# A change to a kernel

A Trainium2 kernel in raw Bass. Each change is traced through the code before it is run; then its result is given, and at the end why.

## The inputs

The reference program's inputs, by name, type and shape:

~~~text
x: float32 [8, 56, 512]
ctx_4096: float32 [8, 1500, 512]
mask_BxSxS2_ff0: float32 [8, 56, 1500]
g_xattn: float32 [1]
g_ffn: float32 [1]
L0_xattn_wq: float32 [512, 4096]
L0_xattn_wk: float32 [512, 1024]
L0_xattn_wv: float32 [512, 1024]
L0_xattn_wo: float32 [4096, 512]
L0_ffn_A: float32 [4, 16, 512]
L0_ffn_B: float32 [4, 512, 16]
L0_ffn_Wr: float32 [4, 512]
~~~

## The kernel

This version passes the check below. Parts that the changes do not touch are left out, as marked.

~~~python
from contextlib import ExitStack
import numpy as np
import concourse.bass as bass
from concourse import mybir
from concourse.alu_op_type import AluOpType as ALU
ACT = mybir.ActivationFunctionType
F32 = mybir.dt.float32
F32R = mybir.dt.float32r
AX_X = mybir.AxisListType.X
P = 128
B, SQ, D = 8, 56, 512
SK = 1500
HKV, REP, DH = 8, 4, 128
DC = D // P
HALF = DH // 2
TOK = B * SQ
ROWS = 2 * SQ
NTT = TOK // ROWS
HALVES = REP // 2
GQ = REP * SQ
GW = REP * DH
ST = 125
NT = SK // ST
SC = 500
NC = SK // SC
CT = SC // ST
PAIR = 2 * DH
VT = NT // 2
PT = NT // 2
STAGE_TILES = NT // 2
HEAD_TILES = REP * TOK // D
STAGE_RING = STAGE_TILES + HEAD_TILES
BANK = 512
RING = 2
PT_SLOTS = 3
EXPERTS, RANK = 4, 16
ER = EXPERTS * RANK
# ... lines 38 to 40 left out
PASSES = ((0, 0), (1, 0), (0, 1))
V_AHEAD = 4
V_REST = VT - V_AHEAD
SCORES = HALVES * NC
K_ITEMS = HKV * NC
SV_ITEMS = HKV * SCORES + (HKV // 2) * VT
T_ITEMS = HKV * PT + NT
PE_STEP = {
    "even": ("K00 S0 S1 K01 K02 S2 S3 K03 K10 S4 S5 K11 K12 K13 V40 K20 T0 T1 K21 V41 K22 T2 K23 PV0 V50 T3 PV1 T4 "
             "V51 PV2 T5 PV3 PV4 PV5"),
    "odd": ("S0 S1 K00 K01 S2 S3 K02 K03 S4 S5 K10 K11 K12 K13 K20 K21 T0 K22 T1 K23 T2 PV0 V00 T3 V01 PV1 PV2 V10 "
# ... lines 52 to 58 stand in the diff
ACT_STEP = {
    "even": "exp0 swap0 exp1 swap1 Q K0 T0 T1 V4 T2 swap2 T3 T4 V5 T5 K1 K2 out",
# ... lines 61 to 67 stand in the diff
    "even": ("mask0 mask1 mask2 mask3 max0 mask4 mask5 max1 cos0 sin0 rot0 cos1 T0 T1 sin1 rot1 norm T2 Q V4 inv cos2 T3 "
             "sin2 T4 rot2 V5 T5 out"),
    "odd": ("mask0 mask1 mask2 max0 mask3 mask4 mask5 max1 norm cos0 sin0 inv T0 rot0 T1 T2 cos1 V0 sin1 rot1 T3 T4 Q V1 "
# ... lines 71 to 81 stand in the diff
        digits = word[len(what):]
        numbers = tuple(int(x) for x in digits) if what in ("K", "V") else (int(digits),) if digits else (0,)
        yield what, numbers
def t_fills(table, kind):
    return [(what, n) for what, (n, *_) in tasks(table[kind]) if what in ("C", "T")]
# ... lines 87 to 92 stand in the diff
def k_item(b, g, c=0):
    return b * K_ITEMS + g * NC + c
def sv_item(b, g, i=0):
    return b * SV_ITEMS + (V_AHEAD + (g // 2) * (2 * SCORES + VT) + (g % 2) * (SCORES + V_REST) + i)
def v_fill(g, m):
    return m - (0 if g % 2 else V_AHEAD)
def t_item(b, g, j, last):
    return b * T_ITEMS + (NT + g * PT + t_place(step_kind(g, last), "T", j))
def c_item(b, m):
    return b * T_ITEMS + (NT + (HKV - 1) * PT + t_place("turn", "C", m))
def wait_apart(eng, sem, value, passed):
    eng.wait_ge(sem, value)
    eng.sem_inc(passed, 1)
class Shared:
    def __init__(self, nc, ctx):
        def sb(name, shape, dt=F32):
            return ctx.enter_context(nc.sbuf_tensor(name, shape, dt))
        def sem(name):
            return ctx.enter_context(nc.semaphore(name))
        self.ident = sb("ident", [P, P])
        self.w = [[sb(f"{n}_{h}", [P, DC, HKV * DH], F32R) for h in ("hi", "lo")] for n in ("wk", "wv")]
        self.stage = sb("stage", [P, STAGE_TILES, D])
        self.w_stage = [self.stage[:, n * (STAGE_TILES // 2):n * (STAGE_TILES // 2) + 2, :].rearrange("p t d -> p (t d)") for n in range(2)]
        self.tables = sb("k_tables", [P, 2, SK])
        self.mask_t = sb("mask_t", [ROWS, SK])
# ... lines 118 to 129 stand in the diff
        self.wo_loaded = [sem(f"wo_loaded{i}") for i in range(2)]
        self.attn_hi, self.attn_lo, self.wo_hi, self.wo_lo = (
            sem(n) for n in ("attn_hi_ready", "attn_lo_ready", "wo_hi_ready", "wo_lo_ready"))
    def output_operands(self, context_halves):
        heads = dict(u=2, h=REP)
        self.attn_s = [half[:, :, :].rearrange("p c s -> p (c s)")[:, 0:2 * REP * TOK].rearrange(
            "p (u h b s) -> p u h b s", b=B, **heads) for half in context_halves]
        self.wo_s = [half[:, :, :].rearrange("p c n -> p (c n)").rearrange("p (u h n) -> p u h n", **heads)
# ... lines 138 to 145 stand in the diff
    slot = m % STAGE_RING
    sp.dma_start(shared.c_slots[slot], ctx_v[bass.ds(b, 1), m].rearrange("b p d -> p (b d)")).then_inc(shared.stage_loaded[slot], 16)
def load_mask(sp, shared, mask, b):
    for r in range(2):
        sp.dma_start(shared.mask_t[r * SQ:(r + 1) * SQ, :],
                     mask[bass.ds(b, 1)].rearrange("b s n -> (b s) n")).then_inc(shared.mask_loaded, 16)
# ... lines 152 to 157 stand in the diff
def query_part(nc, ctx, shared, x, wq, wk, wv, ctx_in, mask, q_cos, q_sin, k_cos, k_sin, q_dram):
    ident, w = shared.ident, shared.w
    w_hi, w_lo, q_stored = shared.w_hi, shared.w_lo, shared.q_stored
    def sb(name, shape, dt=F32):
        return ctx.enter_context(nc.sbuf_tensor(name, shape, dt))
    def sem(name):
        return ctx.enter_context(nc.semaphore(name))
# ... lines 165 to 171 left out
    xT = [sb(f"xT_{n}", [P, DC, TOK], F32R) for n in ("hi", "lo")]
    wq_raw = sb("wq_raw", [P, 2, DC, GW])
    wq_s = [sb(f"wq_{n}", [P, 2, DC, GW], F32R) for n in ("hi", "lo")]
    cos_t = sb("q_cos_t", [P, SQ])
# ... lines 176 to 182 stand in the diff
    wq_loaded = [sem(f"wq_loaded{i}") for i in range(2)]
    wq_first = [sem(f"wq_first{h}") for h in range(REP)]
# ... lines 185 to 191 left out
        sem(n) for n in ("q_ready", "q_free", "q_swapped", "q_sined", "q_cosined", "q_rotated"))
# ... lines 193 to 195 left out
    pairs = HKV // 2
    heads2 = 2 * REP
    block = ctx.enter_context(nc.Block())
    @block.sync
    def _(sp):
# ... lines 201 to 205 left out
        for t in range(NTT):
            sp.dma_start(x_tok[:, t, :], x_v[:, t]).then_inc(x_loaded[t], 16)
        for h in range(REP):
# ... lines 209 to 215 left out
        def two_groups(i, last):
            for u in range(2):
                if not last:
                    sp.wait_ge(wq_hi, i * 2 + (u + 1))
                    wait_apart(sp, wq_lo, i * 2 + (u + 1), sp_passed)
                    src = wq_v[:, :, bass.ds(i * (2 * GW) + (2 + u) * GW, GW)]
                    sp.dma_start(wq_raw[:, u], src).then_inc(wq_loaded[u], 16)
                sp.wait_ge(w_lo, i * 2 + (u + 1))
                if not last:
                    sp.dma_start(shared.w_stage[u],
                                 w_v[u][bass.ds(i + 1, 1)].rearrange("c p n -> p (c n)")).then_inc(shared.w_loaded[u], 16)
                else:
                    for m in range(u * (STAGE_TILES // 2), (u + 1) * (STAGE_TILES // 2)):
                        load_context(nc, sp, shared, context_views(ctx_in), 0, m)
        sp.wait_ge(first_lo, REP)
        with sp.Fori(0, pairs - 1) as i:
            two_groups(i, False)
        for n, table in enumerate((k_cos, k_sin)):
            sp.dma_start(shared.tables[:, n], table).then_inc(shared.tables_loaded, 16)
        load_mask(sp, shared, mask, 0)
        two_groups(pairs - 1, True)
        sp.wait_ge(q_stored[0], 16 * (pairs + 1))
    @block.gpsimd
    def _(pool):
# ... lines 240 to 246 left out
        def two_groups(i, last):
            for u in range(2):
                if not (last and u == 1):
                    wq_low(i * 2 + (u + 1), 1 - u)
                pool.wait_ge(w_hi, i * 2 + (u + 1))
                nc.gpsimd.tensor_tensor(w[u][1][:, bass.ds(i, 1), :], shared.w_stage[u][:, None, :],
                                        f32(w[u][0][:, bass.ds(i, 1), :]), ALU.subtract).then_inc(w_lo, 1)
# ... lines 254 to 262 left out
    def _(act):
# ... lines 264 to 268 left out
        for c in range(DC):
# ... lines 270 to 273 left out
            nc.scalar.activation(xT[0][:, c, :], xT_banks[:, c, 0:TOK], ACT.Copy).then_inc(xT_hi, 1)
        def two_groups(i, first, last):
            for u in range(2):
                if not (last and u == 1):
                    split_wq(i * 2 + (u + 1), 1 - u)
                act.wait_ge(shared.w_loaded[u], i * 16 + 16)
                nc.scalar.activation(w[u][0][:, bass.ds(i, 1), :], shared.w_stage[u][:, None, :],
                                     ACT.Copy).then_inc(w_hi, 1)
                for hh in range(REP):
                    act.wait_ge(q_ready, i * heads2 + (u * REP + hh + 1))
                    act.wait_ge(q_sined, i * heads2 + (u * REP + hh + 1))
                    for lo in range(2):
                        nc.scalar.activation(xT_banks[lo * HALF:(lo + 1) * HALF, hh, 0:TOK],
                                             q_banks[(1 - lo) * HALF:(2 - lo) * HALF, hh, 0:TOK], ACT.Copy).then_inc(q_swapped, 1)
                    if hh == 1 and not (first and u == 0):
                        store_group(i * 2 + (u - 1), 1 - u)
        def store_group(n, u):
            act.wait_ge(q_rotated, (n + 1) * REP)
# ... lines 292 to 299 left out
    def _(pe):
        pe.wait_ge(ident_ready, 1)
        for c in range(DC):
            for t in range(NTT):
                if c == 0:
                    pe.wait_ge(xn_ready, t + 1)
                mm = nc.tensor.transpose(xT_banks[:, c, t * ROWS:(t + 1) * ROWS], xn[:, t, c * P:(c + 1) * P],
                                         ident[0:ROWS, 0:ROWS])
            mm.then_inc(xT_banked, 1)
        def two_groups(i):
            for u in range(2):
                pe.wait_ge(wq_lo, i * 2 + (u + 1))
                for hh in range(REP):
                    pe.wait_ge(q_free, i * heads2 + (u * REP + hh + 1))
                    if u == 0:
                        pe.wait_ge(first_lo, hh + 1)
                    for c in range(DC):
                        if u == 0 and hh == 0:
                            pe.wait_ge(xT_lo, c + 1)
                        for n, (a, m) in enumerate(PASSES):
                            mm = nc.tensor.matmul(q_banks[:, hh, 0:TOK], wq_s[a][:, u, c, hh * DH:(hh + 1) * DH],
                                                  xT[m][:, c, :], start=(c == 0 and n == 0),
                                                  stop=(c == DC - 1 and n == len(PASSES) - 1))
                    mm.then_inc(q_ready, 1)
        with pe.Fori(0, pairs) as i:
            two_groups(i)
    @block.vector
    def _(dve):
        dve.sem_inc(q_free, REP)
        dve.sem_inc(q_sined, REP)
        for t in range(NTT):
            dve.wait_ge(x_loaded[t], 16)
# ... lines 332 to 343 left out
        for c in range(DC):
            dve.wait_ge(xT_hi, c + 1)
            nc.vector.tensor_tensor(xT[1][:, c, :], xT_banks[:, c, 0:TOK], f32(xT[0][:, c, :]),
                                    ALU.subtract).then_inc(xT_lo, 1)
        dve.wait_ge(tables_loaded, 32)
        cos_b = cos_t[:, None, :].broadcast_to([P, B, SQ])
        sin_b = sin_t[:, None, :].broadcast_to([P, B, SQ])
        def two_groups(i):
            for u in range(2):
                dve.wait_ge(q_stored[u], i * 16 + 16)
                for hh in range(REP):
                    n = u * REP + hh
                    s = hh % 2
                    bank = q_banks[:, hh, 0:TOK].rearrange("p (b s) -> p b s", b=B)
                    dve.wait_ge(q_swapped, i * (2 * heads2) + 2 * (n + 1))
                    nc.vector.tensor_tensor(q_sine[:, s], xT_banks[:, hh, 0:TOK].rearrange("p (b s) -> p b s", b=B),
                                            sin_b, ALU.mult).then_inc(q_sined, 1)
                    nc.vector.tensor_tensor(bank, bank, cos_b, ALU.mult).then_inc(q_cosined, 1)
                    dve.wait_ge(q_sined, i * heads2 + (REP + n + 1))
                    dve.wait_ge(q_cosined, i * heads2 + (n + 1))
                    nc.vector.tensor_tensor(q_rot[u][:, :, hh, :], bank, q_sine[:, s], ALU.add).then_inc(q_rotated, 1)
                    dve.wait_ge(q_rotated, i * heads2 + (n + 1))
                    dve.sem_inc(q_free, 1)
        with dve.Fori(0, pairs) as i:
            two_groups(i)
def attention_part(nc, ctx, shared, cT, ctx_in, mask, wo, q_dram, inv_dram, attn_dram):
    ident, stage, w, tables, mask_t = shared.ident, shared.stage, shared.w, shared.tables, shared.mask_t
    stage_loaded, attn, attn_stored = shared.stage_loaded, shared.attn, shared.attn_stored
    def sb(name, shape, dt=F32):
        return ctx.enter_context(nc.sbuf_tensor(name, shape, dt))
    def ps(name, n):
        return ctx.enter_context(nc.psum_tensor(name, [P, n, BANK], F32))
    def sem(name):
        return ctx.enter_context(nc.semaphore(name))
    def halves(name, shape):
        return [sb(f"{name}_{h}", shape, F32R) for h in ("hi", "lo")]
# ... lines 380 to 386 left out
    chunk_max = sb("chunk_max", [ROWS, HALVES, NC])
    neg_max = sb("neg_max", [ROWS, HALVES])
    row_sum = sb("row_sum", [ROWS, HALVES])
    inv_sum = sb("inv_sum", [ROWS, HALVES])
# ... lines 391 to 397 stand in the diff
    k_ready, k_swapped, k_free, k_sined, k_rotated, k_hi, k_lo = (
        sem(n) for n in ("k_ready", "k_swapped", "k_free", "k_sined", "k_rotated", "k_hi_ready", "k_lo_ready"))
# ... lines 400 to 406 left out
    steps2 = HKV // 2
# ... lines 408 to 413 left out
    block = ctx.enter_context(nc.Block())
    @block.sync
    def _(sp):
        def load_q(b, g):
            sp.dma_start(q_raw[:, g % 2], q_dram[g, :, bass.ds(b, 1)].rearrange("p b n -> p (b n)")).then_inc(q_loaded[g % 2], 16)
        for s in range(2):
            sp.sem_inc(attn_stored[s], 16)
# ... lines 421 to 428 left out
        def store_attn(b, g):
            wait_apart(sp, attn_ready, b * HKV + (g + 1), sp_passed)
            u = (g - 1) % 2
            sp.dma_start(attn_dram[(g - 1) % HKV, :, bass.ds(b + (g > 0), 1)].rearrange("p b n -> p (b n)"), attn[:, u]).then_inc(attn_stored[u], 16)
        def batch(b, last):
            if not last:
                wait_apart(sp, t_ready, t_item(b, 0, 0, last) + 1, sp_passed)
            for g in range(HKV):
                if g == HKV - 1 and not last:
                    for m in range(STAGE_RING, NT):
                        wait_apart(sp, t_ready, c_item(b, m - STAGE_RING) + 1, sp_passed)
                        load_context(nc, sp, shared, ctx_v, b + 1, m)
                    wait_apart(sp, sv_free, RING + sv_item(b, g, SCORES), sp_passed)
                    load_mask(sp, shared, mask, b + 1)
# ... lines 443 to 453 stand in the diff
                    sp.dma_start(inv_dram[g].rearrange("h r -> r h"), inv_sum[:, :]).then_inc(inv_stored, 16)
                wait_apart(sp, inv_stored, b * (16 * HKV) + 16 * (g + 1), sp_passed)
                sp.dma_start(inv_b[:, :], inv_dram[g:g + 1].rearrange("g h r -> g (h r)").broadcast_to([P, GQ])).then_inc(inv_loaded, 16)
                if g + 2 < HKV or not last:
                    wait_apart(sp, q_lo, b * HKV + (g + 1), sp_passed)
# ... lines 459 to 464 stand in the diff
        sp.sem_inc(inv_loaded, 16)
# ... lines 466 to 471 stand in the diff
        def k_low(item, s, c):
            pool.wait_ge(k_hi, item + 1)
            nc.gpsimd.tensor_tensor(k[1][:, c * SC:(c + 1) * SC], k_rot[:, s], f32(k[0][:, c * SC:(c + 1) * SC]),
                                    ALU.subtract).then_inc(k_lo, 1)
        for c in range(NC):
            k_low(k_item(0, 0, c), c % 2, c)
# ... lines 478 to 488 stand in the diff
        def k_exchange(item, s):
            act.wait_ge(k_ready, item + 1)
            if not isinstance(item, int) or item >= 2:
                act.wait_ge(k_rotated, item - 1)
            for lo in range(2):
                nc.scalar.activation(k_swap[lo * HALF:(lo + 1) * HALF, s],
                                     k_banks[(1 - lo) * HALF:(2 - lo) * HALF, s, 0:SC], ACT.Copy).then_inc(k_swapped, 1)
# ... lines 496 to 498 left out
        def c_high(item, s, m):
            act.wait_ge(t_ready, item + 1)
            nc.scalar.activation(cT[0][:, :, m * ST:(m + 1) * ST],
                                 t_banks[:, s, 0:DC * ST].rearrange("p (c s) -> p c s", c=DC), ACT.Copy).then_inc(t_hi, 1)
        def q_high(b, g):
            n = g % 2
            act.wait_ge(q_loaded[n], b * (16 * steps2) + 16 * (g // 2 + 1))
            nc.scalar.activation(q[0][:, :], q_raw[:, n], ACT.Copy).then_inc(q_hi, 1)
        def v_high(item, m):
            act.wait_ge(sv_ready, item + 1)
            nc.scalar.activation(v[0][:, 2 * m:2 * m + 2, :],
                                 sv_banks[0:ST, m % 2, :].rearrange("p (t n) -> p t n", t=2), ACT.Copy).then_inc(v_hi, 1)
        for what, (n, *_) in tasks(ACT_STEP["first"]):
            if what == "Q":
# ... lines 513 to 518 left out
                k_high(n, n % 2, n)
            if what == "V":
                v_high(n, n)
# ... lines 522 to 528 stand in the diff
                if what == "exp":
                    act.wait_ge(max_ready, b * (HKV * HALVES) + (g * HALVES + n + 1))
                    nc.scalar.activation(prob[n][:, :], prob[n][:, :], ACT.Exp, bias=neg_max[:, n:n + 1],
                                         accum_out=row_sum[:, n:n + 1]).then_inc(p_ready, 1)
                if what == "Q":
# ... lines 534 to 536 left out
                if what == "K":
                    k_high(kn + n, s, n)
                if what == "out":
# ... lines 540 to 548 stand in the diff
                    c_high(c_item(b, n), t_bank, n)
                if what == "T":
                    act.wait_ge(t_ready, t_item(b, g, n, last) + 1)
                    nc.scalar.activation(pT[:, n % PT_SLOTS, :, 0, :],
                                         t_banks[0:ST, t_bank, 0:2 * GQ].rearrange("p (t n) -> p t n", t=2),
                                         ACT.Copy).then_inc(t_hi, 1)
        with act.Fori(0, B - 1) as b:
            for g in range(HKV):
                step(b, g, False)
        for g in range(HKV):
            step(B - 1, g, True)
    @block.tensor
    def _(pe):
        def k_part(item, s, g, c, d, context_item):
            if d == 0:
                pe.wait_ge(k_free, item + 1)
                if context_item is not None:
                    pe.wait_ge(t_free, context_item + (RING + 1))
            for n, (a, m) in enumerate(PASSES):
                mm = nc.tensor.matmul(k_banks[:, s, 0:SC], w[0][a][:, d, g * DH:(g + 1) * DH],
                                      cT[m][:, d, c * SC:(c + 1) * SC], start=(d == 0 and n == 0),
                                      stop=(d == DC - 1 and n == len(PASSES) - 1))
            if d == DC - 1:
                mm.then_inc(k_ready, 1)
        def v_part(item, g, m, t, context_item):
            if t == 0:
                pe.wait_ge(sv_free, item + 1)
            if context_item is not None:
                pe.wait_ge(t_free, context_item + (RING + 1))
            tile = 2 * m + t
            for d in range(DC):
                for n, (a, mv) in enumerate(PASSES):
                    mm = nc.tensor.matmul(sv_banks[0:ST, m % 2, t * PAIR:(t + 1) * PAIR],
                                          cT[a][:, d, tile * ST:(tile + 1) * ST], w[1][mv][:, d, g * DH:g * DH + PAIR],
                                          start=(d == 0 and n == 0), stop=(d == DC - 1 and n == len(PASSES) - 1))
            if t == 1:
                mm.then_inc(sv_ready, 1)
        def c_transposes(b, item, s, m):
            pe.wait_ge(t_free, item + 1)
            c_stage_ready(pe, b, m)
            for d in range(DC):
                mm = nc.tensor.transpose(t_banks[:, s, d * ST:(d + 1) * ST], c_tile(m)[:, d * P:(d + 1) * P],
                                         ident[0:ST, 0:ST])
            mm.then_inc(t_ready, 1)
        def scores(b, g, i):
            h, c = divmod(i, NC)
            if i == 0:
                pe.wait_ge(q_lo, b * HKV + (g + 1))
            pe.wait_ge(sv_free, sv_item(b, g, i) + 1)
            if h == 0:
                pe.wait_ge(k_lo, k_item(b, g, c) + 1)
            for n, (a, m) in enumerate(PASSES):
                mm = nc.tensor.matmul(sv_banks[0:ROWS, i % 2, 0:SC], q[a][:, h * ROWS:(h + 1) * ROWS],
                                      k[m][:, c * SC:(c + 1) * SC], start=(n == 0), stop=(n == len(PASSES) - 1))
            mm.then_inc(sv_ready, 1)
        def transposes(b, g, s, j, last):
            pe.wait_ge(t_free, t_item(b, g, j, last) + 1)
            if j == 0:
                pe.wait_ge(p_ready, b * (HKV * HALVES) + (g + 1) * HALVES)
            for t in range(2):
                for h in range(HALVES):
                    col = t * GQ + h * ROWS
                    mm = nc.tensor.transpose(t_banks[0:ST, s, col:col + ROWS],
                                             prob[h][:, (2 * j + t) * ST:(2 * j + t + 1) * ST], ident[0:ROWS, 0:ROWS])
            mm.then_inc(t_ready, 1)
        def weigh(b, g, j, last):
            if j == 0:
                pe.wait_ge(o_free, b * HKV + (g + 1))
            pe.wait_ge(t_free, t_item(b, g, j, last) + (RING + 1))
            if g % 2 == 0 and j >= V_AHEAD:
                pe.wait_ge(sv_free, sv_item(b, g, SCORES + v_fill(g, j)) + (RING + 1))
            for t in range(2):
                first, final = j == 0 and t == 0, j == PT - 1 and t == 1
                for a in ((1, 0) if final else (0, 1)):
                    probs = pT[:, j % PT_SLOTS, t].rearrange("p h n -> p (h n)")[:, 0:(2 - a) * GQ]
                    mm = nc.tensor.matmul(o_banks[:, g % 2, 0:(2 - a) * GQ],
                                          v[a][:, 2 * j + t, (g % 2) * DH:(g % 2 + 1) * DH], probs,
                                          start=(first and a == 0), stop=(final and a == 0), skip_group_check=True)
            if j == PT - 1:
                mm.then_inc(o_ready, 1)
        for what, n in tasks(PE_STEP["first"]):
# ... lines 630 to 635 left out
        def step(b, g, last):
            kind = step_kind(g, last)
            turn = kind == "turn"
            for what, n in tasks(PE_STEP[kind]):
                if what in ("C", "T"):
                    t_bank = t_place(kind, what, *n) % 2
                if what == "S":
                    scores(b, g, *n)
                if what == "K":
                    k_part(k_item(b, g + 1, n[0]), ((g + 1) * NC + n[0]) % 2, (g + 1) % HKV, *n,
                           c_item(b, (n[0] + 1) * CT - 1) if turn else None)
                if what == "V":
                    v_part(sv_item(b, g, SCORES + v_fill(g, n[0])), (g + g % 2) % HKV, *n,
                           c_item(b, 2 * n[0] + n[1]) if turn else None)
                if what == "C":
                    c_transposes(b + 1, c_item(b, *n), t_bank, *n)
                if what == "T":
# ... lines 653 to 658 stand in the diff
        for g in range(HKV):
            step(B - 1, g, True)
    @block.vector
    def _(dve):
        for ring in (k_free, sv_free, t_free, o_free):
            dve.sem_inc(ring, RING)
# ... lines 665 to 667 left out
        def k_cos_part(item, s, c):
# ... lines 669 to 671 left out
            nc.vector.tensor_tensor(k_rot[:, s], k_banks[:, s, 0:SC], tables[:, 0, c * SC:(c + 1) * SC],
                                    ALU.mult).then_inc(k_free, 1)
        def k_sin_part(s, c):
            nc.vector.tensor_tensor(k_swap[:, s], k_swap[:, s], tables[:, 1, c * SC:(c + 1) * SC],
                                    ALU.mult).then_inc(k_sined, 1)
        def k_rotate(item, s):
            dve.wait_ge(k_free, item + (RING + 1))
            dve.wait_ge(k_sined, item + 1)
            nc.vector.tensor_tensor(k_rot[:, s], k_rot[:, s], k_swap[:, s], ALU.add).then_inc(k_rotated, 1)
        def c_low(item, s, m):
            dve.wait_ge(t_hi, item + 1)
            dst = slice(m * ST, (m + 1) * ST)
            nc.vector.tensor_tensor(cT[1][:, :, dst], t_banks[:, s, 0:DC * ST].rearrange("p (c s) -> p c s", c=DC),
# ... lines 685 to 688 left out
        def v_low(item, m):
            dve.wait_ge(v_hi, item + 1)
            nc.vector.tensor_tensor(v[1][:, 2 * m:2 * m + 2, :], sv_banks[0:ST, m % 2, :].rearrange("p (t n) -> p t n", t=2),
                                    f32(v[0][:, 2 * m:2 * m + 2, :]), ALU.subtract).then_inc(sv_free, 1)
        dve.wait_ge(shared.tables_loaded, 32)
        for what, (n, *_) in tasks(DVE_STEP["first"]):
            if what == "Q":
# ... lines 696 to 706 left out
        def normalise(b, g):
            dve.wait_ge(o_free, b * HKV + (RING + g))
            dve.wait_ge(inv_loaded, b * (16 * HKV) + 16 * (g + 1))
            dve.wait_ge(attn_stored[(g - 1) % 2], b * (16 * steps2) + 16 * (g // 2 + 1))
            nc.vector.tensor_tensor(attn[:, (g - 1) % 2], o_sum[:, :], inv_b[:, :], ALU.mult).then_inc(attn_ready, 1)
        def step(b, g, last):
            kn = k_item(b, g + 1)
            if g == 0:
                dve.wait_ge(shared.mask_loaded, b * 32 + 32)
            kind = step_kind(g, last)
            for what, (n, *_) in tasks(DVE_STEP[kind]):
                s = ((g + 1) * NC + n) % 2
                if what in ("C", "T"):
                    t_bank = t_place(kind, what, n) % 2
                if what == "mask":
                    h, c = divmod(n, NC)
                    wait_apart(dve, sv_ready, sv_item(b, g, n) + 1, dve_passed)
                    nc.vector.tensor_tensor_reduce(prob[h][:, c * SC:(c + 1) * SC], sv_banks[0:ROWS, n % 2, 0:SC],
                                                   mask_t[:, c * SC:(c + 1) * SC], 1.0, LOWEST, ALU.add, ALU.max,
                                                   chunk_max[:, h, c:c + 1]).then_inc(sv_free, 1)
                if what == "max":
                    dve.wait_ge(sv_free, sv_item(b, g, (n + 1) * NC) + RING)
                    nc.vector.tensor_reduce(neg_max[:, n:n + 1], chunk_max[:, n, :], AX_X, ALU.max,
                                            negate=True).then_inc(max_ready, 1)
                if what == "inv":
# ... lines 732 to 734 left out
                if what == "Q":
# ... lines 736 to 746 left out
                if what == "T":
                    dve.wait_ge(t_hi, t_item(b, g, n, last) + 1)
                    nc.vector.tensor_tensor(pT[:, n % PT_SLOTS, :, 1, :],
                                            t_banks[0:ST, t_bank, 0:2 * GQ].rearrange("p (t n) -> p t n", t=2),
                                            f32(pT[:, n % PT_SLOTS, :, 0, :]), ALU.subtract).then_inc(t_free, 1)
                if what == "out":
                    dve.wait_ge(o_lo_copied, b * HKV + (g + 1))
# ... lines 754 to 765 stand in the diff
                         ACT.Copy).then_inc(shared.attn_hi, 1)
def wo_high(nc, act, shared, n, u):
    act.wait_ge(shared.wo_loaded[u], (n - u) * 8 + 16)
    nc.scalar.activation(shared.wo_s[0][:, u], shared.wo_raw[u], ACT.Copy).then_inc(shared.wo_hi, 1)
def attn_low(nc, eng, ops, shared, n, u):
    eng.wait_ge(shared.attn_hi, n + 1)
    ops.tensor_tensor(shared.attn_s[1][:, u].rearrange("p h b s -> p b h s"), shared.attn_raw[u],
                      f32(shared.attn_s[0][:, u]).rearrange("p h b s -> p b h s"), ALU.subtract).then_inc(shared.attn_lo, 1)
def wo_low(nc, eng, ops, shared, n, u):
# ... lines 775 to 780 stand in the diff
    def sem(name):
        return ctx.enter_context(nc.semaphore(name))
    ident, attn_s, wo_s = shared.ident, shared.attn_s, shared.wo_s
# ... lines 784 to 790 left out
    arT = sb("arT", [P, DC, ER + EXPERTS])
    b_raw = sb("b_raw", [P, DC, EXPERTS, RANK])
# ... lines 793 to 798 left out
    yT = sb("yT", [P, NTT, DC, ROWS])
# ... lines 800 to 807 left out
    gates = sb("gates", [ROWS, NTT, EXPERTS])
    total = sb("total", [ROWS, NTT])
# ... lines 810 to 820 stand in the diff
    yT_banked, yT_ready, z_banked, z_ready = sem("yT_banked"), sem("yT_ready"), sem("z_banked"), sem("z_ready")
    gate_steps, earlier_steps, exp_ready, mid_ready = sem("gate_steps"), sem("earlier_steps"), sem("exp_ready"), sem("mid_ready")
    midT_banked, midT_ready, delta_ready, res_ready, stored = (
        sem(n) for n in ("midT_banked", "midT_ready", "delta_ready", "res_ready", "stored"))
    x_v = x.rearrange("(t b) s d -> (b s) t d", t=NTT)
    out_v = out.rearrange("(t b) s d -> (b s) t d", t=NTT)
    pairs = HKV // 2
    SMALL = 16 * (4 + DC)
# ... lines 829 to 843 stand in the diff
            sp.dma_start(ar[ER:ER + EXPERTS, :], wr).then_inc(small_loaded, 16)
            for n, gate in enumerate((g_xattn, g_ffn)):
                sp.dma_start(gate_raw[:, n:n + 1], gate.rearrange("(a n) -> a n", a=1).broadcast_to([ROWS, 1])).then_inc(small_loaded, 16)
# ... lines 847 to 853 stand in the diff
        sp.wait_ge(stored, 16 * NTT)
    @block.gpsimd
    def _(pool):
# ... lines 857 to 861 left out
    def _(act):
        def y_transposed(t):
# ... lines 864 to 872 stand in the diff
                attn_high(nc, act, shared, i * 2 + u, u)
        act.wait_ge(small_loaded, SMALL)
        nc.scalar.activation(tanh_g[:, :], gate_raw[:, :], ACT.Tanh).then_inc(tanh_ready, 1)
# ... lines 876 to 884 left out
        y_transposed(3)
        act.wait_ge(gate_steps, 4)
# ... lines 887 to 911 stand in the diff
            mm = nc.tensor.transpose(yT_banks[:, 0, c * n:(c + 1) * n], ar[:, c * P:(c + 1) * P], ident[0:n, 0:n])
        mm.then_inc(small_banked, 1)
# ... lines 914 to 925 stand in the diff
            pe.wait_ge(yn_ready, t + 1)
            for c in range(DC):
                mm = nc.tensor.transpose(yT_banks[:, t, c * ROWS:(c + 1) * ROWS], yn[:, t, c * P:(c + 1) * P], ident[0:ROWS, 0:ROWS])
            mm.then_inc(yT_banked, 1)
        def mid_and_logits(t):
            pe.wait_ge(yT_ready, t + 1)
            for c in range(DC):
                mm = nc.tensor.matmul(acc[0:ROWS, 0, t * n:(t + 1) * n], yT[:, t, c], arT[:, c, :],
                                      start=(c == 0), stop=(c == DC - 1))
            mm.then_inc(z_banked, 1)
# ... lines 936 to 941 left out
        for t in range(NTT):
            mm = nc.tensor.transpose(yT_banks[0:ER, 0, t * ROWS:(t + 1) * ROWS], mid[:, t].rearrange("p e r -> p (e r)"), ident[0:ROWS, 0:ROWS])
        mm.then_inc(midT_banked, 1)
        pe.wait_ge(midT_ready, 1)
        for t in range(NTT):
# ... lines 947 to 959 stand in the diff
        nc.vector.tensor_copy(bT[:, :], yT_banks[0:ER, 1, :]).then_inc(small_copied, 1)
        dve.wait_ge(x_loaded, 16)
        dve.wait_ge(tanh_ready, 1)
        for t in range(NTT):
            dve.wait_ge(acc_done, t + 1)
            nc.vector.scalar_tensor_tensor(out=y[:, t], in0=acc[0:ROWS, t, :], scalar=tanh_g[:, 0:1], in1=x_tok[:, t],
                                           op0=ALU.mult, op1=ALU.add).then_inc(y_ready, 1)
            dve.wait_ge(y_ready, t + 1)
# ... lines 968 to 977 left out
        nc.vector.tensor_copy(z[:, :, :], acc[0:ROWS, 0, 0:NTT * (ER + EXPERTS)].rearrange("p (t n) -> p t n", t=NTT)).then_inc(z_ready, 1)
# ... lines 979 to 1010 left out
        nc.vector.tensor_copy(midT[:, :], yT_banks[0:ER, 0, 0:TOK]).then_inc(midT_ready, 1)
        for t in range(NTT):
            dve.wait_ge(delta_ready, t + 1)
            nc.vector.scalar_tensor_tensor(out=res[:, t], in0=acc[0:ROWS, t, :], scalar=tanh_g[:, 1:2], in1=y[:, t],
                                           op0=ALU.mult, op1=ALU.add).then_inc(res_ready, 1)
def flamingo_block(nc, x, ctx_in, mask, g_xattn, g_ffn, wq, wk, wv, wo, a_in, b_in, wr,
                   q_cos, q_sin, k_cos, k_sin, out):
    q_dram = nc.dram_tensor("q_by_head", (HKV, P, B, GQ), F32).ap()
    attn_dram = nc.dram_tensor("attn_by_head", (HKV, P, B + 1, GQ), F32).ap()
    inv_dram = nc.dram_tensor("inv_by_head", (HKV, HALVES, ROWS), F32).ap()
    with ExitStack() as whole:
        shared = Shared(nc, whole)
        with ExitStack() as ctx:
            query_part(nc, ctx, shared, x, wq, wk, wv, ctx_in, mask, q_cos, q_sin, k_cos, k_sin, q_dram)
        cT = [whole.enter_context(nc.sbuf_tensor(f"cT_{h}", [P, DC, SK], F32R)) for h in ("hi", "lo")]
# ... lines 1026 to 1059 left out
~~~

## The check

Each version is built for the chip and then run in the instruction-level simulator with its race detector on. The run must end, and the outputs must be finite and agree with the reference within bounds. A version can fail by a data race, a semaphore race, a deadlock, NaN or inf, wrong values, a read of memory that it has not written, or a refusal by the build. The simulator fills memory that was never written with NaN and refuses most reads of bytes that still belong to an earlier tile. The race detector takes semaphore waits and drains, with what follows from them, as order. Queue order serves between TensorE's matmuls and transposes, except in the row-tile case below; on another engine it does not order a compute instruction's write after an earlier compute instruction's read, whatever the distance. It also counts as data races, when nothing orders them, two engines on one PSUM bank and 32-partition quadrant, reads included; two matmuls from different row tiles of one tiling mode into one bank and quadrant; and two Pool instructions in which different Q7 cores both read or both write the same 16 partitions, the cores being counted from each operand's start partition. A wait on an engine's compute instruction covers its earlier compute instructions. Most reads of SBUF or PSUM bytes last written under another tensor's name are refused, padding included.

## Change 1, to the kernel above

~~~diff
--- before.py
+++ after.py
@@ -52,7 +52,7 @@
             "T4 V11 PV3 V20 V21 T5 V30 V31 PV4 PV5"),
     "turn": ("C0 C1 S0 S1 C2 C3 S2 S3 C4 C5 K00 S4 K01 S5 C6 C7 K02 K03 C8 C9 K10 K11 C10 C11 K12 K13 T0 T1 K20 K21 "
              "K22 PV0 K23 T2 V00 T3 V01 PV1 T4 PV2 V10 PV3 V11 T5 V20 V21 V30 V31 PV4 PV5"),
-    "last": "S0 S1 S2 S3 S4 S5 T0 T1 T2 PV0 T3 PV1 T4 PV2 T5 PV3 PV4 PV5",
+    "last": "S0 S1 S2 S3 S4 S5 O0 T0 T1 T2 PV0 T3 PV1 T4 PV2 T5 PV3 PV4 PV5 O1",
     "first": ("C0 C1 C2 V00 C3 V01 C4 K00 C5 K01 K02 C6 K03 V10 C7 V11 C8 K10 C9 K11 C10 K12 C11 K13 V20 K20 K21 "
               "K22 K23 V21 V30 V31"),
 }
@@ -61,7 +61,8 @@
     "odd": "exp0 swap0 exp1 swap1 T0 T1 Q T2 T3 V0 T4 swap2 K0 V1 K1 T5 V2 V3 K2 out",
     "turn": ("C0 C1 C2 C3 C4 C5 exp0 C6 C7 exp1 C8 C9 swap0 C10 C11 T0 swap1 T1 Q T2 K0 T3 swap2 V0 T4 V1 V2 T5 K1 "
              "V3 K2 out"),
-    "last": "wo0 exp0 exp1 attn0 T0 T1 T2 T3 T4 T5 out",
+    "pre": "exp0 swap0 exp1 swap1 Q K0 T0 T1 V4 T2 swap2 T3 wo0 T4 V5 T5 K1 K2 attn0 out",
+    "last": "exp0 exp1 wo1 attn1 T0 T1 T2 T3 T4 T5 out wo2 attn2",
     "first": "C0 C1 C2 C3 V0 C4 C5 C6 swap0 C7 V1 C8 C9 K0 C10 C11 swap1 Q K1 swap2 V2 K2 V3",
 }
 DVE_STEP = {
@@ -71,11 +72,13 @@
             "cos2 T5 sin2 V2 rot2 V3 out"),
     "turn": ("C0 C1 mask0 mask1 C2 C3 mask2 mask3 max0 C4 C5 mask4 mask5 max1 norm C6 C7 C8 C9 cos0 C10 C11 T0 sin0 rot0 "
              "inv cos1 T1 T2 T3 T4 Q V0 sin1 cos2 V1 rot1 sin2 T5 rot2 V2 V3 out"),
-    "last": "mask0 mask1 mask2 max0 mask3 mask4 mask5 max1 norm inv T0 T1 T2 T3 T4 T5 out",
+    "last": "mask0 mask1 mask2 max0 mask3 mask4 mask5 max1 norm inv O1 T0 T1 T2 T3 T4 T5 out",
     "first": "C0 C1 C2 C3 V0 C4 C5 C6 cos0 sin0 C7 V1 rot0 C8 C9 C10 C11 cos1 sin1 rot1 Q cos2 sin2 V2 rot2 V3",
 }
 def step_kind(g, last):
     return ("last" if last else "turn") if g == HKV - 1 else ("odd" if g % 2 else "even")
+def act_kind(g, last):
+    return "pre" if last and g == HKV - 2 else step_kind(g, last)
 def tasks(order):
     for word in order.split():
         what = word.rstrip("0123456789")
@@ -87,6 +90,7 @@
 def t_place(kind, what, n):
     fills = t_fills(PE_STEP, kind)
     assert fills == t_fills(ACT_STEP, kind) == t_fills(DVE_STEP, kind)
+    assert t_fills(ACT_STEP, "pre") == t_fills(ACT_STEP, "even")
     return fills.index((what, n))
 def f32(ap):
     return ap.bitcast(F32)
@@ -118,12 +122,14 @@
         self.head_rows = sb("head_rows", [P, B, REP, SQ])
         head_tiles = self.head_rows[:, :, :, :].rearrange("p b h s -> p (b h s)")[:, 0:HEAD_TILES * D].rearrange("p (t d) -> p t d", d=D)
         self.c_slots = [(self.stage if n < STAGE_TILES else head_tiles)[0:ST, n % STAGE_TILES, :] for n in range(STAGE_RING)]
+        self.low_banks = ctx.enter_context(nc.psum_tensor("low_banks", [P, 2 * RING, BANK], F32))
         self.k_work = sb("k_work", [P, max(4 * SC, REP * D)])
         self.attn = sb("attn", [P, 2, GQ])
         self.stage_loaded = [sem(f"stage_loaded{i}") for i in range(STAGE_RING)]
         self.w_loaded = [sem(f"w_loaded{i}") for i in range(2)]
         self.tables_loaded, self.mask_loaded = sem("k_tables_loaded"), sem("mask_loaded")
         self.w_hi, self.w_lo = sem("w_hi_ready"), sem("w_lo_ready")
+        self.group_done = sem("group_done")
         self.q_stored = [sem(f"q_stored{i}") for i in range(2)]
         self.attn_stored = [sem(f"attn_stored{i}") for i in range(2)]
         self.attn_loaded = [sem(f"attn_loaded{i}") for i in range(2)]
@@ -138,8 +144,8 @@
                      for half in self.w[0]]
         self.wo_raw = [flat[:, 0:REP * D].rearrange("p (h n) -> p h n", h=REP)
                        for flat in (self.stage[:, :, :].rearrange("p u n -> p (u n)"), self.k_work[:, :])]
-        self.attn_raw = [self.tables[:, :, :].rearrange("p u n -> p (u n)")[:, 0:REP * TOK].rearrange(
-            "p (b h s) -> p b h s", b=B, h=REP), self.head_rows[:, :, :, :]]
+        self.attn_raw = [self.head_rows[:, :, :, :], self.tables[:, :, :].rearrange("p u n -> p (u n)")[:, 0:REP * TOK].rearrange(
+            "p (b h s) -> p b h s", b=B, h=REP)]
 def context_views(ctx_in):
     return ctx_in.rearrange("b (t p) d -> b t p d", p=ST)
 def load_context(nc, sp, shared, ctx_v, b, m):
@@ -152,6 +158,12 @@
 def load_wo(sp, shared, wo, g, u):
     sp.dma_start(shared.wo_raw[u], wo.rearrange("(g h p) n -> g p h n", h=REP, p=P)[bass.ds(g, 1)].rearrange(
         "g p h n -> p (g h) n")).then_inc(shared.wo_loaded[u], 16)
+def output_loads(sp, shared, wo, attn_dram, i, passed):
+    for u in range(2):
+        sp.wait_ge(shared.attn_lo, i * 2 + (u + 1))
+        wait_apart(sp, shared.wo_lo, i * 2 + (u + 1), passed)
+        load_wo(sp, shared, wo, i * 2 + (2 + u), u)
+        load_attn(sp, shared, attn_dram, i * 2 + (2 + u), u)
 def load_attn(sp, shared, attn_dram, g, u):
     sp.dma_start(shared.attn_raw[u].rearrange("p b h s -> p (b h s)"),
                  attn_dram[bass.ds(g, 1), :, 1:B + 1].rearrange("g p b n -> p (g b n)")).then_inc(shared.attn_loaded[u], 16)
@@ -176,7 +188,7 @@
     sin_t = sb("q_sin_t", [P, SQ])
     q_sine = sb("q_sine", [P, 2, B, SQ])
     q_rot = [sb("q_rot", [P, B, REP, SQ]), shared.head_rows]
-    xT_banks = ctx.enter_context(nc.psum_tensor("xT_banks", [P, DC, BANK], F32))
+    xT_banks = shared.low_banks
     q_banks = ctx.enter_context(nc.psum_tensor("q_banks", [P, REP, BANK], F32))
     sp_passed = sem("q_sp_passed")
     x_loaded, tables_loaded = [sem(f"x_loaded{t}") for t in range(NTT)], sem("q_tables_loaded")
@@ -391,7 +403,8 @@
     inv_b = sb("inv_b", [P, GQ])
     o_lo = sb("o_lo", [P, GQ])
     o_sum = sb("o_sum", [P, GQ])
-    k_banks, sv_banks, t_banks, o_banks = ps("k_banks", RING), ps("sv_banks", RING), ps("t_banks", RING), ps("o_banks", RING)
+    k_banks, sv_banks = shared.low_banks[:, 0:RING], shared.low_banks[:, RING:2 * RING]
+    t_banks, o_banks = ps("t_banks", RING), ps("o_banks", RING)
     q_loaded = [sem(f"q_loaded{i}") for i in range(2)]
     sp_passed, dve_passed = sem("sp_passed"), sem("dve_passed")
     sv_ready, sv_free, v_hi = sem("sv_ready"), sem("sv_free"), sem("v_hi_ready")
@@ -443,11 +456,9 @@
                 if g == HKV - 1 and last:
                     sp.wait_ge(k_lo, k_item(b, g, NC - 1) + 1)
                     sp.wait_ge(sv_ready, sv_item(b, g - 1, SCORES + v_fill(g - 1, VT - 1)) + 1)
-                    for u in range(2):
-                        sp.wait_ge(attn_stored[u], 16 * (b * steps2 + 2 + u))
-                        load_attn(sp, shared, attn_dram, u, u)
-                        if u == 0:
-                            load_wo(sp, shared, wo, 1, 1)
+                    sp.wait_ge(attn_stored[1], 16 * (b * steps2 + 3))
+                    load_wo(sp, shared, wo, 1, 1)
+                    load_attn(sp, shared, attn_dram, 1, 1)
                 store_attn(b, g)
                 wait_apart(sp, inv_ready, b * (HKV * HALVES) + (g + 1) * HALVES, sp_passed)
                 with nc.allow_non_contiguous_dma("224 numbers"):
@@ -459,6 +470,9 @@
                     load_q(b + (g + 2) // HKV, (g + 2) % HKV)
                 if g == 1 and last:
                     load_wo(sp, shared, wo, 0, 0)
+                if g == 2 and last:
+                    sp.wait_ge(attn_stored[0], 16 * (b * steps2 + 2))
+                    load_attn(sp, shared, attn_dram, 0, 0)
                 if not last:
                     for m in range(2 * g, min(2 * g + 2, STAGE_RING)):
                         load_context(nc, sp, shared, ctx_v, b + 1, m)
@@ -466,6 +480,7 @@
         with sp.Fori(0, B - 1) as b:
             batch(b, False)
         batch(B - 1, True)
+        output_loads(sp, shared, wo, attn_dram, 0, sp_passed)
         store_attn(B, 0)
     @block.gpsimd
     def _(pool):
@@ -478,11 +493,12 @@
         def batch(b, last):
             for g in range(1, HKV + 1 - last):
                 for c in range(NC):
+                    if last and g == HKV - 1 and c == 1:
+                        wo_low(nc, pool, nc.gpsimd, shared, 0, 0)
                     k_low(k_item(b, g, c), (g * NC + c) % 2, c)
         with pool.Fori(0, B - 1) as b:
             batch(b, False)
         batch(B - 1, True)
-        wo_low(nc, pool, nc.gpsimd, shared, 0, 0)
         attn_low(nc, pool, nc.gpsimd, shared, 0, 0)
     @block.scalar
     def _(act):
@@ -522,7 +538,7 @@
         def step(b, g, last):
             kn = k_item(b, g + 1)
             kind = step_kind(g, last)
-            for what, (n, *_) in tasks(ACT_STEP[kind]):
+            for what, (n, *_) in tasks(ACT_STEP[act_kind(g, last)]):
                 s = ((g + 1) * NC + n) % 2
                 if what in ("C", "T"):
                     t_bank = t_place(kind, what, n) % 2
@@ -540,9 +556,11 @@
                     act.wait_ge(o_ready, b * HKV + (g + 1))
                     nc.scalar.activation(o_lo[:, :], o_banks[:, g % 2, GQ:2 * GQ], ACT.Copy).then_inc(o_lo_copied, 1)
                 if what == "wo":
-                    wo_high(nc, act, shared, n, n)
+                    if n == 2:
+                        act.wait_ge(shared.group_done, 1)
+                    wo_high(nc, act, shared, n, n % 2)
                 if what == "attn":
-                    attn_high(nc, act, shared, n, n)
+                    attn_high(nc, act, shared, n, n % 2)
                 if what == "V":
                     v_high(sv_item(b, g, SCORES + v_fill(g, n)), n)
                 if what == "C":
@@ -653,6 +671,11 @@
                     transposes(b, g, t_bank, *n, last)
                 if what == "PV":
                     weigh(b, g, *n, last)
+                if what == "O":
+                    if n[0] == 0:
+                        pe.wait_ge(k_free, k_item(b, g, NC - 1) + (RING + 1))
+                        pe.wait_ge(sv_free, sv_item(b, g, SCORES - 1) + (RING + 1))
+                    project_group(nc, pe, shared, n[0], n[0], n[0] == 0)
         with pe.Fori(0, B - 1) as b:
             for g in range(HKV):
                 step(b, g, False)
@@ -754,12 +777,17 @@
                     nc.vector.tensor_tensor(o_sum[:, :], o_banks[:, g % 2, 0:GQ], o_lo[:, :], ALU.add).then_inc(o_free, 1)
                 if what == "norm":
                     normalise(b, g)
+                if what == "O":
+                    dve.wait_ge(shared.wo_lo, n)
+                    dve.wait_ge(shared.attn_lo, n)
+                    split_low(nc, dve, shared, n, n)
         with dve.Fori(0, B - 1) as b:
             for g in range(HKV):
                 step(b, g, False)
         for g in range(HKV):
             step(B - 1, g, True)
         normalise(B, 0)
+        split_low(nc, dve, shared, 2, 0)
 def attn_high(nc, act, shared, n, u):
     act.wait_ge(shared.attn_loaded[u], (n - u) * 8 + 16)
     nc.scalar.activation(shared.attn_s[0][:, u].rearrange("p h b s -> p b h s"), shared.attn_raw[u],
@@ -775,6 +803,23 @@
     eng.wait_ge(shared.wo_hi, n + 1)
     ops.tensor_tensor(shared.wo_s[1][:, u], shared.wo_raw[u], f32(shared.wo_s[0][:, u]),
                       ALU.subtract).then_inc(shared.wo_lo, 1)
+def split_low(nc, dve, shared, n, u):
+    wo_low(nc, dve, nc.vector, shared, n, u)
+    attn_low(nc, dve, nc.vector, shared, n, u)
+def project(nc, shared, t, h, u, first, last):
+    for n, (a, m) in enumerate(PASSES):
+        mm = nc.tensor.matmul(shared.low_banks[0:ROWS, t, :],
+                              shared.attn_s[a][:, u, h].rearrange("p b s -> p (b s)")[:, t * ROWS:(t + 1) * ROWS],
+                              shared.wo_s[m][:, u, h, :], start=(first and n == 0),
+                              stop=(last and n == len(PASSES) - 1), skip_group_check=True)
+    return mm
+def project_group(nc, pe, shared, g, u, first=False):
+    pe.wait_ge(shared.attn_lo, g + 1)
+    pe.wait_ge(shared.wo_lo, g + 1)
+    for h in range(REP):
+        for t in range(NTT):
+            mm = project(nc, shared, t, h, u, first and h == 0, False)
+    mm.then_inc(shared.group_done, 1)
 def output_part(nc, ctx, shared, x, wo, a_in, b_in, wr, g_xattn, g_ffn, attn_dram, out):
     def sb(name, shape, dt=F32):
         return ctx.enter_context(nc.sbuf_tensor(name, shape, dt))
@@ -810,11 +855,11 @@
     inv_total = sb("inv_total", [ROWS, NTT])
     mid = sb("mid", [ROWS, NTT, EXPERTS, RANK])
     midT = sb("midT", [ER, TOK])
-    acc = ctx.enter_context(nc.psum_tensor("acc", [P, NTT, BANK], F32))
+    acc = shared.low_banks
     yT_banks = ctx.enter_context(nc.psum_tensor("yT_banks", [P, NTT, BANK], F32))
     sp_passed = sem("o_sp_passed")
-    x_loaded, small_loaded = sem("o_x_loaded"), sem("small_loaded")
-    group_done, acc_done, tanh_ready, y_ready = sem("group_done"), sem("acc_done"), sem("tanh_ready"), sem("y_ready")
+    x_loaded, small_loaded, group_done = sem("o_x_loaded"), sem("small_loaded"), shared.group_done
+    acc_done, tanh_ready, y_ready = sem("acc_done"), sem("tanh_ready"), sem("y_ready")
     stats_ready, mv_ready, var_ready, std_ready, rstd_ready, yn_ready = (
         sem(f"o_{n}_ready") for n in ("stats", "mv", "var", "std", "rstd", "yn"))
     small_banked, small_copied = sem("small_banked"), sem("small_copied")
@@ -829,15 +874,8 @@
     block = ctx.enter_context(nc.Block())
     @block.sync
     def _(sp):
-        def two_groups(i):
-            for u in range(2):
-                sp.wait_ge(shared.attn_lo, i * 2 + (u + 1))
-                wait_apart(sp, shared.wo_lo, i * 2 + (u + 1), sp_passed)
-                load_wo(sp, shared, wo, i * 2 + (2 + u), u)
-                load_attn(sp, shared, attn_dram, i * 2 + (2 + u), u)
         for u in range(2):
             sp.wait_ge(shared.attn_stored[u], 16 * (B * (HKV // 2) + 1 + u))
-        two_groups(0)
         sp.dma_start(x_tok[:, :, :], x_v).then_inc(x_loaded, 16)
         with nc.allow_non_contiguous_dma("small operands"):
             sp.dma_start(ar[0:ER, :], a_in.rearrange("e r f -> (e r) f")).then_inc(small_loaded, 16)
@@ -847,7 +885,7 @@
             for c in range(DC):
                 sp.dma_start(b_raw[:, c], b_in[:, c * P:(c + 1) * P, :].rearrange("e o r -> o e r")).then_inc(small_loaded, 16)
         with sp.Fori(1, pairs - 1) as i:
-            two_groups(i)
+            output_loads(sp, shared, wo, attn_dram, i, sp_passed)
         for t in range(NTT):
             sp.wait_ge(res_ready, t + 1)
             sp.dma_start(out_v[:, t], res[:, t]).then_inc(stored, 16)
@@ -864,9 +902,10 @@
             act.wait_ge(yT_banked, t + 1)
             nc.scalar.activation(yT[:, t], yT_banks[:, t, 0:DC * ROWS].rearrange("p (c n) -> p c n", c=DC),
                                  ACT.Copy).then_inc(yT_ready, 1)
-        wo_high(nc, act, shared, 1, 1)
-        attn_high(nc, act, shared, 1, 1)
-        with act.Fori(1, pairs) as i:
+        act.wait_ge(group_done, 2)
+        wo_high(nc, act, shared, 3, 1)
+        attn_high(nc, act, shared, 3, 1)
+        with act.Fori(2, pairs) as i:
             for u in range(2):
                 act.wait_ge(group_done, i * 2 + (u - 1))
                 wo_high(nc, act, shared, i * 2 + u, u)
@@ -887,25 +926,9 @@
         nc.scalar.activation(exps[:, :, :], shifted[:, :, :], ACT.Exp).then_inc(exp_ready, 1)
     @block.tensor
     def _(pe):
-        def project(t, h, u, first, last):
-            for n, (a, m) in enumerate(PASSES):
-                mm = nc.tensor.matmul(acc[0:ROWS, t, :],
-                                      attn_s[a][:, u, h].rearrange("p b s -> p (b s)")[:, t * ROWS:(t + 1) * ROWS],
-                                      wo_s[m][:, u, h, :], start=(first and n == 0),
-                                      stop=(last and n == len(PASSES) - 1), skip_group_check=True)
-            return mm
-        def group(g, u, first=False):
-            pe.wait_ge(shared.attn_lo, g + 1)
-            pe.wait_ge(shared.wo_lo, g + 1)
-            for h in range(REP):
-                for t in range(NTT):
-                    mm = project(t, h, u, first and h == 0, False)
-            mm.then_inc(group_done, 1)
-        group(0, 0, True)
-        group(1, 1)
         with pe.Fori(1, pairs - 1) as i:
             for u in range(2):
-                group(i * 2 + u, u)
+                project_group(nc, pe, shared, i * 2 + u, u)
         pe.wait_ge(small_loaded, SMALL)
         n = ER + EXPERTS
         for c in range(DC):
@@ -914,12 +937,12 @@
         for c in range(DC):
             mm = nc.tensor.transpose(yT_banks[0:ER, 1, c * P:(c + 1) * P], b_raw[:, c].rearrange("p e r -> p (e r)"), ident[:, :])
         mm.then_inc(small_banked, 1)
-        group(HKV - 2, 0)
+        project_group(nc, pe, shared, HKV - 2, 0)
         pe.wait_ge(shared.attn_lo, HKV)
         pe.wait_ge(shared.wo_lo, HKV)
         for t in range(NTT):
             for h in range(REP):
-                mm = project(t, h, 1, False, h == REP - 1)
+                mm = project(nc, shared, t, h, 1, False, h == REP - 1)
             mm.then_inc(acc_done, 1)
         pe.wait_ge(small_copied, 2)
         def transpose_y(t):
@@ -947,13 +970,10 @@
             nc.tensor.matmul(acc[0:ROWS, t, :], midT[:, t * ROWS:(t + 1) * ROWS], bT[:, :], start=True, stop=True).then_inc(delta_ready, 1)
     @block.vector
     def _(dve):
-        def split_group(n, u):
-            wo_low(nc, dve, nc.vector, shared, n, u)
-            attn_low(nc, dve, nc.vector, shared, n, u)
-        split_group(1, 1)
-        with dve.Fori(1, pairs) as i:
+        split_low(nc, dve, shared, 3, 1)
+        with dve.Fori(2, pairs) as i:
             for u in range(2):
-                split_group(i * 2 + u, u)
+                split_low(nc, dve, shared, i * 2 + u, u)
         dve.wait_ge(small_banked, 1)
         nc.vector.tensor_copy(arT[:, :, :], yT_banks[:, 0, 0:DC * (ER + EXPERTS)].rearrange("p (c n) -> p c n", c=DC)).then_inc(small_copied, 1)
         dve.wait_ge(small_banked, 2)
~~~

### Trace

1. The hunks in order.
   - The PE "last" row gains O0 and O1. ACT gains a "pre" row with wo0 and attn0, and its "last" row gains wo1, attn1, wo2 and attn2. The DVE "last" row gains O1.
   - `act_kind` and one assert are added.
   - `low_banks`, four PSUM banks, is made in Shared, as is `group_done`.
   - `attn_raw` swaps: slot 0 is head_rows, slot 1 is tables.
   - `output_loads` is lifted out. `xT_banks`, `k_banks`/`sv_banks` and `acc` become views of low_banks.
   - SP loads attention group 0 at g==2 and group 1 at g==7, then runs output_loads for groups 2 and 3.
   - Pool does wo_low(0) before k_low c==1 of group 7.
   - `split_low`, `project` and `project_group` are shared, and the output part starts from groups 2 and 3.

2. Tables. "pre" holds T0 to T5 in order, as "even" does, so both asserts hold. `word.rstrip` splits wo0, attn0 and O1 properly. PE uses `n[0]`, while DVE unpacks `(n, *_)`. ACT bank numbers come from kind "even", matching PE.

3. PSUM space. The query part has 4+4 banks, attention 4+2+2, output 4+4, so eight each time. k_banks is banks 0-1 and sv_banks is banks 2-3. No bytes of these four banks change tensor name, because every user of them is a view of low_banks. A projection writes 112 partitions by 512 fp32, exactly one bank.

4. Does wo0 overwrite wk before the K matmuls are done? It writes w[0][0] flat 0..2047, including the d=0 and d=1 columns of group 7. In "pre", swap2 precedes wo0, and `act.wait_ge(k_ready, item + 1)` for c=2 is met by the last matmul of K23. Pool's wo_low writes w[0][1] after `eng.wait_ge(shared.wo_hi, n + 1)`, so it is later too. The source stage was loaded at g==1, as before.

5. Does attn0 overwrite cT under V51? attn_s u=0 covers flat 0..1791, while V5 reads d=0 columns 1250..1499, so they overlap. In "pre", V5 comes before attn0, and v_high waits for sv_ready of that fill, which is raised at t==1 after V51. On PE, K23 is earlier than V51. Pool's attn_low into cT[1] waits for attn_hi 1. The ordering therefore holds for both halves.

6. head_rows is loaded at g==2 of batch 7. Its last readers are C6 to C8 in the turn step of batch 6. SP has since waited for inv_ready of batch 7. DVE raises that after masks of scores that PE issued later than those transposes.
   The DRAM source is head 0, columns 1..8, whose last write is store_attn(7,1) on attn_stored[0]. The count is 16 initially plus 16*29, giving 480, and the wait is 16*(28+2)=480. The next store on that semaphore is at g==3, so nothing else can meet it.

7. Group 1 at g==7. Its last store is (7,2), value 16+16*30=496, and the wait is 16*31=496. The g==4 store cannot supply it early, since normalise(7,4) already waited for 448+48=496. tables and k_work are free after the k_lo wait for item 191: sine and cosine reads precede rotation, k_high and k_low.

8. output_loads(0) now runs before the block that waits for all stores. Could it read attn_dram[2] too early? Its last write is store (7,3), value 496. normalise(7,5) waits for 448+48=496, and SP's store_attn(7,5) waited for that attn_ready. Head 3: store (7,4) gives 512, normalise(7,6) waits for 448+64=512, and SP waited through store 6. Both reads are ordered through DVE.
   The loads overwrite stage and head_rows after attn_lo and wo_lo reach 1, and k_work and tables after they reach 2.

9. wo_lo and attn_lo now rise from Pool and DVE in one block. Can a wait for 1 be met by DVE? `dve.wait_ge(shared.wo_lo, n)` and `dve.wait_ge(shared.attn_lo, n)` with n=1 come first, so Pool's increment always precedes. DVE makes all later ones.

10. O0 writes all four low banks. k_free wait: k_item(7,7,2)=191, plus 3 gives 194, and the total is 2+192=194, all cosine reads. ACT's swap reads of banks 0-1 need an order as well. The start of k_cos_part is left out, but `pe.wait_ge(shared.attn_lo, g + 1)` covers them: attn_lo follows attn_hi, and attn0 follows swap2 on ACT. sv_free: sv_item(7,7,5)=575, wait 578, reached with mask5. v_high's reads precede v_low's sv_free increments. After that no engine reads these banks until acc_done.

11. Flags. `first and h == 0` gives start once per bank t, on n==0 of group 0. The Trainium skill's PSUM page says first_mm clears the bank's bits in the written quadrants. Intermediate T and PV matmuls go to t_banks and o_banks, so the sums and bits survive to O1 and the output block. Group 7 stops each bank. The same [0:112] rows and a full row tile are used throughout.

12. Cycles in the last step. PE O0 needs mask5, Pool's attn_low and, behind it, ACT's attn0; none needs T0 of g=7. ACT: exp0 and exp1 need max, which DVE gives before O1. DVE O1 needs wo1 and attn1, which need SP's g==7 loads, issued before store_attn(7,7). PE T2 needs DVE T0, after O1, which needs nothing from PE beyond S5. ACT wo2 waits for group_done 1 and wo_loaded[0] 32. SP issues that load after the batch, upon attn_lo 1. PE O1 needs lo 2, already produced. DVE split_low(2,0) needs wo_hi 3. Pool's wo_low before k_low c=1 waits only for wo0, itself before K1 on ACT. No cycle appears.

13. Reuse of operand slots. Group 2 overwrites u=0 after group_done 1 and group 3 overwrites u=1 after 2. In the loop, i=2,u=0 waits 3 for group 4, while i=3,u=1 waits 6 for group 7. PE has groups 2..5 in Fori(1,3), then 6 and 7. wo_loaded for n=3 is 2*8+16=32, two loads; for n=4 it is 48, three loads. DVE low writes follow the hi increments, so they inherit the PE order. SP's loop 1..2 loads groups 4..7, with full attn_stored waits 528 and 544 before it.

14. Operands and wait runs. Pool reads SBUF only, and its operands all start at partition 0. O0 has four consecutive PE waits, as the first query matmul has (wq_lo, q_free, first_lo, xT_lo). The moving operand is 512 wide, F32R on both sides, and VectorE's pairs lie in one start quadrant.

15. Weighing. The riskiest new access is PE's O0 write to banks that ACT and DVE read as k_banks and sv_banks. It is closed by the k_free and sv_free waits, with attn_lo covering ACT's swaps. Next is the early read of attn_dram groups 2 and 3, closed by normalise's attn_stored wait. No fault stands on the printed lines. The remaining risk lies in the left-out lines, such as the exact aliases inside k_work. The forecast is that the version passes.

Verdict before the run: it passes the check (chance of passing: 86 in 100).

### Result

The version passed the check. It also gave the right result on a Trainium2 chip.

## Why change 1 passed

A near version failed with a semaphore race:

~~~text
SemaphoreRace: DVE (I-8027) increments semaphore 125:attn_lo_ready from 1 to 2 and is not ordered after PE (I-6168)'s wait for it >= 1, which can be met by Pool (I-1333) (incremented it to 1) and also by this update: on hardware the wait may pass after either.
~~~

From that version to this one:

~~~diff
--- before.py
+++ after.py
@@ -779,4 +779,6 @@
                     normalise(b, g)
                 if what == "O":
+                    dve.wait_ge(shared.wo_lo, n)
+                    dve.wait_ge(shared.attn_lo, n)
                     split_low(nc, dve, shared, n, n)
         with dve.Fori(0, B - 1) as b:
~~~

Two engines now raise `attn_lo` in one block. Pool raises it to 1 with `attn_low(nc, pool, nc.gpsimd, shared, 0, 0)`, DVE raises it to 2 in O1, and PE waits for 1 in O0 through `pe.wait_ge(shared.attn_lo, g + 1)`.

Nothing else orders Pool's increment before DVE's. ACT does attn0 before attn1, but that does not hold DVE behind Pool. SP's load for group 1 waits for the last `k_lo`, and Pool issues `attn_low` only after that `k_low`.

`dve.wait_ge(shared.attn_lo, n)` with n=1 supplies the order: DVE cannot increment until Pool has, so PE's wait for 1 is always first met by Pool's completed low half.

The near version lacks this wait and its `wo_lo` twin. Its message says that PE's wait for 1 can be met by Pool and also by the DVE update. PE could then multiply with `attn_s[1][:, 0]` unwritten by Pool; that wrong product is not run.

The rule, one threshold not meetable by different increments, comes from the check and the message. The message names only `attn_lo`. For `wo_lo`, Pool's `wo_low` precedes the `k_low` that SP waits for before loading group 1, so it was likely already ordered.

The trace in hindsight. Step 9 decided it: it quotes both DVE waits and draws the order "Pool's increment always precedes", which is what the near version lacks. Recounted and right: attn_stored 480, 496 and 512, k_free 194, sv_free 578, wo_loaded 32 and 48.

Step 15 ranks the O0 bank reuse as riskiest and does not list the shared semaphore as a risk, though step 9 had closed it. Step 10 met left-out lines of `k_cos_part` and covered them by attn_lo; step 15 left the aliases inside k_work open. The pass settles both for the simulator, and the separate chip run gave the right result.

To carry over. When a change lets a second engine increment a semaphore that another engine first raises in the same block, and a wait for the first one's count could also be met by the second one's increment, check that the second engine's increment is ordered after the first one's, as by a wait for its count, or after the wait that the first one meets. Order on the engine that feeds both does not give this.
